# A change to a kernel

A Trainium2 kernel in raw Bass. Each change is traced through the code before it is run; then its result is given, and at the end why.

## The inputs

From the reference program:

~~~python
kernel_name = 'mk_hybrid_d1_jaxref_r8_7b8462'
~~~

The reference program's inputs, by name, type and shape:

~~~text
L0_attn_a_x: float32 [2, 1024, 128]
L0_attn_a_Wq: float32 [128, 1024]
L0_attn_a_Wkv: float32 [128, 128]
L0_attn_a_Wout: float32 [1024, 128]
L0_attn_a_bout: float32 [128]
L0_attn_a_rel_emb: float32 [32, 16]
L0_attn_b_qkv_w: float32 [128, 384]
L0_attn_b_qkv_b: float32 [384]
L0_attn_b_w1_write: float32 [128, 64]
L0_attn_b_w2_write: float32 [128, 64]
L0_attn_b_w1_read: float32 [128, 64]
L0_attn_b_w2_read: float32 [128, 64]
L0_attn_b_kv_geo_w: float32 [128, 256]
L0_attn_b_out_w: float32 [128, 128]
L0_attn_b_out_b: float32 [128]
L0_attn_b_kv_gate: float32 []
L0_attn_b_mem_scale: float32 [16]
L0_attn_b_decay_logits: float32 [16]
L0_ffn_router_w: float32 [128, 8]
L0_ffn_w1: float32 [8, 128, 512]
L0_ffn_b1: float32 [8, 512]
L0_ffn_w2: float32 [8, 512, 128]
L0_ffn_b2: float32 [8, 128]
~~~

## The kernel

This version passes the check below. Parts that the changes do not touch are left out, as marked.

~~~python
import numpy as np
import concourse.bass as bass
from concourse import mybir
from contextlib import ExitStack
F32 = mybir.dt.float32
F32R = mybir.dt.float32r
BF16 = mybir.dt.bfloat16
I32 = mybir.dt.int32
ALU = mybir.AluOpType
ACT = mybir.ActivationFunctionType
AX = mybir.AxisListType
P = 128
BATCH, SEQ, D = 2, 1024, 128
TOK = BATCH * SEQ
TILES = TOK // P
QT = SEQ // P
BANK = 512
BLK = BANK // P
EPS = 1e-5
MASKED = 1e30
A_HEADS, A_DH = 16, 64
# ... lines 22 to 24 left out
B_HEADS, B_DH = 16, 8
GRP = 4
REP = P // (GRP * B_DH)
PAIRS = 21
ROWS = 7 * B_HEADS
E, F, CAP = 8, 512, TOK // 8
FB = F // P
SLOTS = E * CAP
DW = D + 4
class Chain:
    def __init__(self, eng, sem):
        self.eng, self.sem, self.n = eng, sem, 0
    def __call__(self, ins):
        self.n += 1
        ins.then_inc(self.sem, 1)
        self.eng.wait_ge(self.sem, self.n)
class Phase:
    def __init__(self, nc, name):
        self.nc, self.name = nc, name
# ... lines 44 to 46 left out
    def sem(self, name):
        sem = self.ctx.enter_context(self.nc.semaphore(f"{self.name}_{name}"))
        self.used.append(sem)
        return sem
    def psum(self, name, shape):
        return self.ctx.enter_context(self.nc.psum_tensor(f"{self.name}_{name}", shape, F32))
    def sb(self, name, shape, dt=F32):
        return self.ctx.enter_context(self.nc.sbuf_tensor(f"{self.name}_{name}", shape, dt))
    def block(self):
        return self.ctx.enter_context(self.nc.Block())
    def __exit__(self, *a):
# ... lines 58 to 62 left out
            else:
                runs.append(range(n, n + 1))
        for run in runs:
# ... lines 66 to 72 stand in the diff
        self.mean, self.rstd, self.gate = (rows[:, :, D + i] for i in range(1, 4))
# ... lines 74 to 86 stand in the diff
    for i in range(c * BLK):
        nc.tensor.matmul(out, route.ones_bf[:, :], route.mask_bf[:, i:i + 1, :].to_broadcast([P, BLK, E]), start=False, stop=False)
    for s in range(1, BLK):
        ins = nc.tensor.matmul(out[:, s:BLK, :], route.ones_bf[:, :], route.mask_bf[:, c * BLK:(c + 1) * BLK - s, :], start=False, stop=s == BLK - 1)
    return ins
def dispatch(nc, name, X, stats, xn, xnT, ident, router, route, first, xe_dram, sent, loads, out_b=None):
    NC = TILES // BLK
    CHUNKS = range(first, NC)
    with Phase(nc, name) as ph:
        var, rank, best, mask, mask_bf, ex = route.var, route.rank, route.best, route.mask, route.mask_bf, route.ex
        kept, row, m1, m2, m3, m4, found, slot = route.kept, route.row, route.m1, route.m2, route.m3, route.m4, route.found, route.slot
        dev = ph.sb("dev", [P, TILES])
        bank = [ph.psum(f"bank{i}", [P, BANK]) for i in range(NC)]
        logit = [ph.psum(f"logit{i}", [P, BANK // E, E]) for i in range(2)]
        count = [ph.psum(f"count{i}", [P, BANK // E, E]) for i in range(2)]
# ... lines 102 to 108 stand in the diff
        block = ph.block()
        loads(block)
        parts = (range(0, 2 * BLK), range(2 * BLK, TILES)) if first == 0 else tuple(range(c * BLK, (c + 1) * BLK) for c in CHUNKS)
        def nth(c):
            return c - first + 1
        @block.tensor
        def _(pe):
            def turn(c):
                for j in range(BLK):
                    i = c * BLK + j
                    pe.wait_ge(xn_ready, i - first * BLK + 1)
                    ins = nc.tensor.transpose(bank[c][:, j * P:(j + 1) * P], xn[:, i, 0:D], ident[:, :])
                ins.then_inc(turned, 1)
            def logits(c):
                pe.wait_ge(copied, nth(c))
                for i in range(c * BLK, (c + 1) * BLK):
                    at = 1 + (i % QT) * P
                    ins = nc.tensor.matmul(logit[c % 2][:, i, :], xnT[:, i // QT, at:at + P], router[:, :], start=True, stop=True)
                ins.then_inc(routed, 1)
            def counts(c):
                pe.wait_ge(masked, nth(c))
                if c >= first + 2:
                    pe.wait_ge(placed, nth(c) - 2)
                count_places(nc, route, c, count[c % 2][:, 0:BLK, :]).then_inc(counted, 1)
            if first == 0:
                turn(0)
                logits(0)
                counts(0)
                turn(1)
                for c in range(1, NC):
                    logits(c)
# ... lines 140 to 145 stand in the diff
                    for j in range(BLK):
                        ins = nc.tensor.transpose(bank[k][:, j * P:(j + 1) * P], O_all[:, c * BLK + j, :], ident[:, :])
                    ins.then_inc(y_turned, 1)
# ... lines 149 to 158 left out
        def _(act):
            def deviation(k):
                act.wait_ge(var_ready, k + 1)
                rows = slice(parts[k].start, parts[k].stop)
                nc.scalar.activation(dev[:, rows], var[:, rows], ACT.Sqrt).then_inc(dev_ready, 1)
            def copy(c):
                act.wait_ge(turned, nth(c))
                b, at = c // (QT // BLK), 1 + (c % (QT // BLK)) * BANK
                nc.scalar.activation(xnT[:, b, at:at + BANK], bank[c][:, :], ACT.Copy).then_inc(copied, 1)
# ... lines 168 to 174 stand in the diff
                    act.wait_ge(y_turned, k + 1)
                    nc.scalar.activation(oT[k][:, :], bank[k][:, :], ACT.Copy).then_inc(y_moved, 1)
            deviation(0)
            if first:
# ... lines 179 to 187 left out
        def _(dve):
            link = Chain(dve, chain)
            def variance(k):
                for i in parts[k]:
                    ins = nc.vector.bn_aggr(route.moments[:, i, :], stats[:, i, :])
                link(ins)
                rows = slice(parts[k].start, parts[k].stop)
                nc.vector.tensor_scalar(var[:, rows], route.rstd[:, rows], EPS, None, ALU.add).then_inc(var_ready, 1)
            def inverse(k):
                rows = slice(parts[k].start, parts[k].stop)
                dve.wait_ge(dev_ready, k + 1)
                link(nc.vector.reciprocal(route.rstd[:, rows], dev[:, rows]))
            def normal(c):
                for i in range(c * BLK, (c + 1) * BLK):
                    nc.vector.tensor_scalar(xn[:, i, 0:D], X[:, i, :], route.mean[:, i:i + 1], route.rstd[:, i:i + 1],
                                            ALU.subtract, ALU.mult).then_inc(xn_ready, 1)
# ... lines 204 to 215 stand in the diff
                link(nc.vector.tensor_reduce(chunk(m4, c), chunk(ex, c), AX.X, ALU.add))
                link(nc.vector.reciprocal(chunk(m4, c), chunk(m4, c)))
                nc.vector.tensor_tensor(chunk(route.gate, c), chunk(m3, c), chunk(m4, c), ALU.mult)
            def place(c):
# ... lines 220 to 225 left out
                nc.vector.scalar_tensor_tensor(chunk(slot, c), chunk(found, c), -1.0, chunk(route.spare, c), ALU.add, ALU.add).then_inc(placed, 1)
            def add_out(k):
                tiles = slice((first + k) * BLK, (first + k + 1) * BLK)
                dve.wait_ge(y_done, k + 1)
                nc.vector.tensor_tensor(X[:, tiles, :], X[:, tiles, :], bank[k][:, :].rearrange("p (j d) -> p j d", j=BLK), ALU.add).then_inc(summed, 1)
                dve.wait_ge(summed, k + 1)
# ... lines 232 to 238 stand in the diff
            if first == 0:
                inverse(0)
                normal(0)
                variance(1)
# ... lines 243 to 247 left out
                normal(2)
                normal(3)
                for c in range(1, NC):
                    choose(c)
# ... lines 252 to 261 stand in the diff
                    choose(c)
                    weigh(c)
# ... lines 264 to 270 stand in the diff
                send_tiles(nc, range(c * BLK, (c + 1) * BLK), route, xe_dram, sent)
def send_tiles(nc, tiles, route, xe_dram, sent):
# ... lines 273 to 279 stand in the diff
    UNITS = GROUPS * HS
    RING, SLOTS_S, RUN = 4, 3, 3
    QAT, RAT, YAT = 2, 5, 3
# ... lines 283 to 309 left out
    def in_turn(g, j):
        if 0 < g <= GROUPS:
            for i in steps_at(g - 1, j):
                yield "a", (g - 1, i)
                yield "b", (g - 1, i)
            if j == RAT:
                yield "r", g - 1
        if 2 <= g and j == YAT:
# ... lines 318 to 326 stand in the diff
        score = [ph.psum(f"score{i}", [P, 2 * BANK]) for i in range(2)]
        bank = [ph.psum(f"slot{i}", [P, BANK]) for i in range(SLOTS_S)]
        o_ps = ph.psum("o", [P, BANK])
        QS = [QS_0, [ph.sb(f"QS1{c}", [P, BLK, P], F32R) for c in "ab"]]
# ... lines 331 to 333 left out
        R = [ph.sb(f"R{i}", [P, BANK]) for i in range(2)]
        OT = [ph.sb(f"OT{i}", [P, BANK]) for i in range(2)]
        wide = [ph.sb(f"wide{i}", [P, BANK]) for i in range(2)]
        m_far, m_all = ph.sb("m_far", [P, HS]), ph.sb("m_all", [P, HS])
        rowsum, rinv = [ph.sb(f"rowsum{i}", [P, HS]) for i in range(2)], [ph.sb(f"rinv{i}", [P, HS]) for i in range(2)]
        first_done, qk_done, far_done, max_done, exp_done = (ph.sem(n) for n in ("first_done", "qk_done", "far_done", "max_done", "exp_done"))
        slot_filled, moved_a, moved_b = ph.sem("slot_filled"), ph.sem("moved_a"), ph.sem("moved_b")
# ... lines 341 to 346 stand in the diff
        def emptied(u):
            kind, key = kinds[u]
            if kind == "a":
                return moved_a, step_no[key] + 1
            if kind == "b":
                return moved_b, step_no[key] + 1
            if kind == "q":
# ... lines 354 to 360 stand in the diff
                if u >= SLOTS_S:
                    pe.wait_ge(*emptied(u - SLOTS_S))
                return bank[u % SLOTS_S]
            def queries(g):
                b, s = place(g)
                dst = open_slot(slot["q", g])
# ... lines 367 to 371 left out
                ins.then_inc(slot_filled, 1)
# ... lines 373 to 389 left out
            def turn(g, i, half):
                dst = open_slot(slot["ab"[half], (g, i)])
                if i == 0:
                    pe.wait_ge(exp_done, (g + 1) * HS)
                for jj in range(BLK):
                    ins = nc.tensor.transpose(dst[:, jj * P:(jj + 1) * P], probs(g)[:, 2 * jj + half, i * P:(i + 1) * P], ident[:, :])
                ins.then_inc(slot_filled, 1)
# ... lines 397 to 407 left out
            def spread_inverse(g):
                dst = open_slot(slot["r", g])
# ... lines 410 to 413 left out
                ins.then_inc(slot_filled, 1)
            def project(g):
                b, s = place(g)
                dst = open_slot(slot["y", g])
                pe.wait_ge(scaled, g + 1)
                if g == 0:
                    pe.wait_ge(biased, 1)
                for jj in range(BLK):
# ... lines 422 to 427 stand in the diff
                if j == 0 and g >= 2:
                    for i in range((steps(g - 2) - 1) // RUN * RUN, steps(g - 2)):
                        values(g - 2, i)
                if 0 < g <= GROUPS:
# ... lines 432 to 438 left out
                        spread_inverse(g - 1)
                if g >= 2 and j == YAT:
# ... lines 441 to 448 stand in the diff
                b, s = place(g)
                t, nk = g * HS + j, P * steps(g)
# ... lines 451 to 453 left out
                if j == 0 and g in (0, QT):
                    dve.wait_ge(bias_loaded[g // QT], 16)
# ... lines 456 to 477 left out
            def scale_sums(g):
# ... lines 479 to 482 left out
                nc.vector.tensor_tensor(OT[g % 2][:, :], o_ps[:, :], R[g % 2][:, :], ALU.mult).then_inc(scaled, 1)
            def add(g):
                b, s = place(g)
                u = slot["y", g]
                dve.wait_ge(slot_filled, u + 1)
                if s == 0 and tile(g) == 0:
                    dve.wait_ge(biased, b + 1)
                if s:
                    dve.wait_ge(added, g // QT * QT - QT + tile(g) + 1)
                x = X[:, b * QT + tile(g), :]
                nc.vector.tensor_tensor(x, x, bank[u % SLOTS_S][:, 0:P], ALU.add).then_inc(added, 1)
# ... lines 494 to 499 stand in the diff
                if j == 0 and g >= 2:
                    scale_sums(g - 2)
                if 0 < g <= GROUPS:
                    for i in steps_at(g - 1, j):
                        move(g - 1, i)
                    if j == 1:
# ... lines 506 to 511 stand in the diff
                u = slot["q", g]
                act.wait_ge(slot_filled, u + 1)
                if g >= 3:
                    act.wait_ge(queries_ready, 2 * (g - 2))
                nc.scalar.activation(raw[g % 2][:, :], bank[u % SLOTS_S][:, :], ACT.Copy, scale=scale).then_inc(copied, 1)
            def high_queries(g, half):
# ... lines 518 to 521 left out
                nc.scalar.activation(QS[g % 2][half].rearrange("p j q -> p (j q)")[own, :], raw[g % 2][own, :], ACT.Copy).then_inc(high_done, 1)
# ... lines 523 to 543 left out
            for g, j in TICKS:
# ... lines 545 to 551 left out
                        spread_rows(g - 1)
                if g + 1 < GROUPS and j == QAT:
                    copy_queries(g + 1)
# ... lines 555 to 560 stand in the diff
        @block.gpsimd
        def _(pool):
            def split_queries(g):
                for half in range(2):
# ... lines 565 to 568 left out
                    nc.gpsimd.tensor_tensor(q[other, :], raw[g % 2][own, :], q[own, :].bitcast(F32), ALU.subtract).then_inc(queries_ready, 1)
                pool.wait_ge(queries_ready, 2 * g)
            def widen(g):
                pool.wait_ge(inverted, g + 1)
                if g >= 2:
                    pool.wait_ge(slot_filled, slot["r", g - 2] + 1)
# ... lines 575 to 578 left out
            copies(pool, "bias", 0)
            for g in range(GROUPS):
                widen(g)
# ... lines 582 to 587 stand in the diff
                    copies(pool, "bias", 1)
                if g == 3:
                    copies(pool, "lines")
def attention_b(nc, name, QS4, KS4, V9, O_all, ident, hmask, ones_r, later, cols, bias_out, X, stats, w_out, xn, xnT, router, route, keep):
    NG = B_HEADS // GRP
    HALF = BANK // P
    S_STEPS = tuple((qt, c) for qt in range(QT) for c in range(1 + qt // HALF))
    T_STEPS = tuple((c, kt) for c in range(SEQ // BANK) for kt in range((c + 1) * HALF))
    PER = len(S_STEPS)
    GROUPS = BATCH * NG
# ... lines 598 to 600 left out
    RING, SLOTS_S = 4, 3
# ... lines 602 to 632 left out
    slot, opened, by_other = {}, 0, {}
# ... lines 634 to 638 left out
        for kind, k in (("max", turns_max(n)), ("out", turns_out(n))) + BESIDE.get(n, ()):
# ... lines 640 to 644 left out
    with Phase(nc, name) as ph:
        st = ph.psum("st", [P, GRP, BANK])
        bank = [ph.psum(f"slot{i}", [P, BANK]) for i in range(SLOTS_S)]
# ... lines 648 to 652 left out
        both = ph.sb("both", [P, GRP, HALF])
# ... lines 654 to 656 left out
        slot_filled, slot_free = ph.sem("slot_filled"), ph.sem("slot_free")
        joined, high, max_ready = ph.sem("joined"), ph.sem("high"), ph.sem("max_ready")
        shift_ready = ph.sem("shift_ready")
        st_done, exp_done, masked = ph.sem("st_done"), ph.sem("exp_done"), ph.sem("masked")
        pv_done, out_ready, inverted = ph.sem("pv_done"), ph.sem("out_ready"), ph.sem("inverted")
        oT = [xnT[:, 1, 1 + i * BANK:1 + (i + 1) * BANK] for i in range(2)]
        half, slope = ph.sb("half", [P, QT]), ph.sb("slope", [P, QT])
        x_biased, oT_ready, summed, var_ready, guessed = (ph.sem(n) for n in ("x_biased", "oT_ready", "summed", "var_ready", "guessed"))
        xn_ready, xnT_ready, ranked, exped, marked, placed, chain = (ph.sem(n) for n in ("xn_ready", "xnT_ready", "ranked", "exped", "marked", "placed", "chain"))
# ... lines 666 to 679 left out
        def place(m):
            G = m // PER
# ... lines 682 to 684 left out
            def open_slot(u):
                if u >= SLOTS_S:
                    pe.wait_ge(*emptied(u - SLOTS_S))
                return bank[u % SLOTS_S]
# ... lines 689 to 698 left out
            def turn_normal(c):
                pe.wait_ge(xn_ready, c + 1)
                turn(slot["xt", c], xn[:, c * BLK:(c + 1) * BLK, 0:D])
            def logits(c):
                dst = open_slot(slot["logit", c])
                pe.wait_ge(xnT_ready, c + 1)
                for j in range(BLK):
                    at = 1 + c * BANK + j * P
                    ins = nc.tensor.matmul(dst[:, j * E:(j + 1) * E], xnT[:, 0, at:at + P], router[:, :], start=True, stop=True)
                ins.then_inc(slot_filled, 1)
            def counts(c):
                dst = open_slot(slot["count", c])
                pe.wait_ge(marked, c + 1)
                count_places(nc, route, c, dst[:, 0:BLK * E].rearrange("p (t e) -> p t e", e=E)).then_inc(slot_filled, 1)
# ... lines 713 to 760 left out
            def turn(u, blocks):
                dst = open_slot(u)
                for j in range(HALF):
                    ins = nc.tensor.transpose(dst[:, j * P:(j + 1) * P], blocks[:, j, :], ident[:, :])
                ins.then_inc(slot_filled, 1)
# ... lines 766 to 793 left out
        def _(dve):
# ... lines 795 to 808 left out
            def finish_max(m):
                half = half_of(m)
                G = m // PER
                h = halves_before[m]
                dve.wait_ge(*emptied(slot["s", m, GRP - 1]))
                found = least[G % 2][:, 0, :, half * HALF:(half + 1) * HALF]
                if half:
                    nc.vector.tensor_tensor(both[:, :, :], found, least[G % 2][:, 1, :, HALF:], ALU.min).then_inc(joined, 1)
                    dve.wait_ge(joined, G + 1)
                    found = both[:, :, :]
                found = found.rearrange("p a q -> p q a")
                dst = cols[G % 2][:, half * HALF:(half + 1) * HALF, :].rearrange("p q (a r) -> p q a r", a=GRP)
# ... lines 821 to 832 left out
            def normalize(k):
# ... lines 834 to 837 left out
                got = bank[u % SLOTS_S][:, :].rearrange("p (j a r) -> p j a r", j=HALF, a=GRP)
# ... lines 839 to 842 left out
                dst = O_all[:, at:at + HALF, g * GRP * B_DH:(g + 1) * GRP * B_DH].rearrange("p j (a d) -> p j a d", a=GRP)
# ... lines 844 to 846 left out
            def add_out(c):
# ... lines 848 to 856 left out
            def variance():
                for i in range(QT):
                    ins = nc.vector.bn_aggr(route.moments[:, i, :], stats[:, i, :])
                link(ins)
                nc.vector.memset(half[:, :], -0.5)
                nc.vector.tensor_scalar(route.token[:, :], route.spare[:, :], -(SLOTS + 1.0), None, ALU.add)
                nc.vector.tensor_scalar(route.var[:, 0:QT], route.rstd[:, 0:QT], EPS, None, ALU.add).then_inc(var_ready, 1)
            def inverse():
                r = route.rstd[:, 0:QT]
                dve.wait_ge(guessed, 1)
                for _ in range(2):
                    link(nc.vector.tensor_tensor(slope[:, :], r, route.var[:, 0:QT], ALU.mult))
                    link(nc.vector.scalar_tensor_tensor(slope[:, :], slope[:, :], -0.5, r, ALU.mult, ALU.mult))
                    link(nc.vector.scalar_tensor_tensor(r, slope[:, :], 1.5, r, ALU.add, ALU.mult))
            def normal(c):
                for i in range(c * BLK, (c + 1) * BLK):
                    ins = nc.vector.tensor_scalar(xn[:, i, 0:D], X[:, i, :], route.mean[:, i:i + 1], route.rstd[:, i:i + 1], ALU.subtract, ALU.mult)
                ins.then_inc(xn_ready, 1)
            def choose(c):
                u = slot["logit", c]
                got = bank[u % SLOTS_S][:, 0:BLK * E].rearrange("p (t e) -> p t e", e=E)
# ... lines 878 to 889 stand in the diff
                kept, row, total = chunk(route.kept, c), chunk(route.row, c), chunk(route.m4, c)
                dve.wait_ge(exped, c + 1)
                nc.vector.tensor_reduce(chunk(route.m3, c), chunk(route.ex, c), AX.X, ALU.max)
                link(nc.vector.tensor_reduce(total, chunk(route.ex, c), AX.X, ALU.add))
                link(nc.vector.reciprocal(total, total))
                nc.vector.tensor_tensor(chunk(route.gate, c), chunk(route.m3, c), total, ALU.mult)
                dve.wait_ge(slot_filled, u + 1)
# ... lines 897 to 926 left out
        def _(act):
# ... lines 928 to 934 left out
            for n in range(0, STEPS + 1):
# ... lines 936 to 944 left out
                for kind, c in BESIDE.get(n, ()):
                    if kind in ("ot", "xt"):
                        u = slot[kind, c]
                        act.wait_ge(slot_filled, u + 1)
                        dst = oT[c][:, :] if kind == "ot" else xnT[:, 0, 1 + c * BANK:1 + (c + 1) * BANK]
# ... lines 950 to 954 left out
        def _(sp):
# ... lines 956 to 958 left out
        def _(pool):
# ... lines 960 to 985 left out
def opening(nc, t, X, token, xn, xnT, tab, col, wkv, rel, g_sb, by_dist_dram, bias_near, upper_bf, ones_bf, KH, KL, Vd, wqa, raw, QS,
            wq_loaded, expand, expanded, load_bias):
    NC = TILES // BLK
    ident = col["ident"]
    lo, hi = COLS["bucket"]
    with Phase(nc, "open") as ph:
        stats, mv = ph.sb("stats", [P, TILES, 6]), ph.sb("mv", [P, TILES, 2])
        var, dev, rstd = ph.sb("var", [P, TILES]), ph.sb("dev", [P, TILES]), ph.sb("rstd", [P, TILES])
        g_ps = ph.psum("g", [P, BANK])
        bank = [ph.psum(f"bank{i}", [P, BANK]) for i in range(2)]
# ... lines 996 to 1001 left out
        chain, var_ready, dev_ready = ph.sem("chain"), ph.sem("var_ready"), ph.sem("dev_ready")
        xn_ready, turned, copied = ph.sem("xn_ready"), ph.sem("turned"), ph.sem("copied")
# ... lines 1004 to 1039 left out
            def turn(c):
                if c >= 2:
                    pe.wait_ge(copied, c - 1)
                for j in range(BLK):
                    i = c * BLK + j
                    pe.wait_ge(xn_ready, i + 1)
                    ins = nc.tensor.transpose(bank[c % 2][:, j * P:(j + 1) * P], xn[:, i, 0:D], ident[:, :])
                ins.then_inc(turned, 1)
# ... lines 1048 to 1127 left out
            def inverse(b):
                dve.wait_ge(dev_ready, b + 1)
                link(nc.vector.reciprocal(rstd[:, tiles(b)], dev[:, tiles(b)]))
            def normal(c):
                for i in range(c * BLK, (c + 1) * BLK):
                    nc.vector.tensor_scalar(xn[:, i, 0:D], X[:, i, :], mv[:, i, 0:1], rstd[:, i:i + 1],
                                            ALU.subtract, ALU.mult).then_inc(xn_ready, 1)
# ... lines 1135 to 1161 left out
            nc.vector.tensor_scalar(xn[:, :, D].bitcast(I32), col["spare"], -1.0, None, ALU.add)
            nc.vector.tensor_copy(token, col["token"])
            nc.vector.tensor_copy(ones_bf[:, :], col["ones"])
def experts(nc, name, route, b1T, w1, w2, b2, weights, sent, xe_dram, ident, stored, keep, rows_out, last_row, fetch):
    with Phase(nc, name) as ph:
        RING = 2
# ... lines 1168 to 1176 left out
        relu_act, relu_dve, y_done, biased, ye_ready = (ph.sem(n) for n in ("relu_act", "relu_dve", "y_done", "biased", "ye_ready"))
# ... lines 1178 to 1203 left out
            def turn(e):
                if e >= RING:
                    pe.wait_ge(xeT_ready, e - RING + 1)
                for c in range(2):
                    pe.wait_ge(normed, 2 * e + c + 1)
                    ins = nc.tensor.transpose(t_ps[e % RING][:, c * P:(c + 1) * P], xen[e % RING][:, c, :], ident[:, :])
                ins.then_inc(turned, 1)
# ... lines 1211 to 1264 left out
            def normal(e):
                dve.wait_ge(xe_ready[e], 16)
                if e >= RING:
                    dve.wait_ge(turned, e - RING + 1)
                for c in range(2):
                    x = xe[:, 2 * e + c, :]
                    nc.vector.tensor_scalar(xen[e % RING][:, c, :], x[:, 0:D], x[:, D + 1:D + 2], x[:, D + 2:D + 3],
                                            ALU.subtract, ALU.mult).then_inc(normed, 1)
# ... lines 1273 to 1322 left out
        bank = [ph.psum(f"bank{i}", [P, BANK]) for i in range(NB)]
        acc, flip = ph.psum("acc", [P, BANK]), ph.psum("flip", [P, BATCH, BLK, 64])
        g_done, g_moved, chain = ph.sem("g_done"), ph.sem("g_moved"), ph.sem("chain")
# ... lines 1326 to 1332 left out
        var, dev, rstd = ph.sb("var", [P, TILES]), ph.sb("dev", [P, TILES]), ph.sb("rstd", [P, TILES])
        var_ready, dev_ready = ph.sem("var_ready"), ph.sem("dev_ready")
        xn_ready, x_turned, copied = ph.sem("xn_ready"), ph.sem("x_turned"), ph.sem("copied")
# ... lines 1336 to 1340 left out
        key = [L_room[:, (2 * NK + i) * D:(2 * NK + i + 1) * D].rearrange("p (h d) -> p h d", h=H) for i in range(NK)]
# ... lines 1342 to 1582 left out
            def variance(b):
                for i in range(b * QT, (b + 1) * QT):
                    ins = nc.vector.bn_aggr(mv[:, i, :], stats[:, i, :])
                link(ins)
                tiles = slice(b * QT, (b + 1) * QT)
                nc.vector.tensor_scalar(var[:, tiles], mv[:, tiles, 1], EPS, None, ALU.add).then_inc(var_ready, 1)
            def inverse(b):
                tiles = slice(b * QT, (b + 1) * QT)
                dve.wait_ge(dev_ready, b + 1)
                link(nc.vector.reciprocal(rstd[:, tiles], dev[:, tiles]))
            def normal(c):
                for i in range(c * BLK, (c + 1) * BLK):
                    nc.vector.tensor_scalar(xn[:, i, 0:D], X[:, i, :], mv[:, i, 0:1], rstd[:, i:i + 1],
                                            ALU.subtract, ALU.mult).then_inc(xn_ready, 1)
# ... lines 1597 to 1664 left out
            def weigh(b):
                dve.wait_ge(scaled_read, b + 1)
                dve.wait_ge(flipped, b + 1)
                nc.vector.tensor_tensor(z[:, b * QT:(b + 1) * QT, :].rearrange("p (c j) h -> p c j h", c=2),
                                        flip[:, b, :, :].rearrange("p j (c k) -> p c j k", c=2)[:, :, :, 0:H],
                                        inv[:, b, 1, :, :].rearrange("p (c j) h -> p c j h", c=2), ALU.mult).then_inc(nz, 1)
# ... lines 1671 to 1750 left out
COLS, at = {}, 0
for key, width in (("ident", P), ("upper", P), ("ones", P), ("window", P), ("prio", TILES * E), ("spare_e", TILES * E),
                   ("spare", TILES), ("token", TILES), ("sel", 3 * 32), ("hmask", GRP), ("qscale", 2), ("bucket", BIAS_M)):
# ... lines 1754 to 1766 left out
    put("prio", np.tile(E - np.arange(E), (P, TILES)))
# ... lines 1768 to 1795 left out
def build(nc, t, out):
    ctx = ExitStack()
    with ctx:
        def sb(name, shape, dt=F32):
            return ctx.enter_context(nc.sbuf_tensor(name, shape, dt))
        def dram(name, shape):
            return nc.dram_tensor(name, shape, F32, kind="Internal")
        rows, xn, xnT = sb("rows", [P, TILES, DW]), sb("xn", [P, TILES, DW]), sb("xnT", [P, BATCH, SEQ + 1])
        X = rows[:, :, 0:D]
        tab = sb("tab", [P, TABLE_W])
        col = {k: tab[:, lo:hi] for k, (lo, hi) in COLS.items()}
        ident = col["ident"]
        upper_bf, ones_bf = sb("upper_bf", [P, P], BF16), sb("ones_bf", [P, P], BF16)
        wkv = sb("wkv", [P, 2, 2, A_DH])
        woa, bouta = sb("woa", [P, A_HEADS * A_DH // P, D]), sb("bouta", [P, D])
        router, b1T = sb("router", [P, E]), sb("b1T", [P, FB, E])
# ... lines 1812 to 1816 left out
        slot = sb("slot", [P, TILES], I32)
        stats = sb("stats", [P, TILES, 6])
        bias_dram = dram("bias_by_query_and_key", [A_HEADS * P, BIAS_W])
        by_dist_dram = dram("bias_by_distance", [B_HEADS, BIAS_M])
        xe_dram, moved = [dram(f"to_experts{k}", [SLOTS + TOK, DW]) for k in range(2)], dram("moved", [SLOTS + TOK, D])
        def row(a, n, offset=0):
            return bass.AP(tensor=a.tensor, offset=offset, ap=[[0, P], [1, n]])
        attn = ExitStack()
        KH, KL = (attn.enter_context(nc.sbuf_tensor(n, [P, TOK], F32R)) for n in ("KH", "KL"))
        Vd = attn.enter_context(nc.sbuf_tensor("Vd", [P, TILES, P], F32))
        wqa = attn.enter_context(nc.sbuf_tensor("wqa", [P, A_HEADS * A_DH], F32))
        bias_near = attn.enter_context(nc.sbuf_tensor("bias_near", [P, A_HEADS, BANK], F32))
        ph = attn.enter_context(Phase(nc, "setup"))
        rel = ph.sb("rel", [BUCKETS + 1, A_HEADS])
        g_sb = ph.sb("g_sb", [A_HEADS, BIAS_M])
        zfill, late, small, out_loaded = (ph.sem(n) for n in ("zfill", "late", "small", "out_loaded"))
        wq_loaded, bias_loaded = ph.sem("wq_loaded"), [ph.sem(f"bias_loaded{i}") for i in range(2)]
        expanded = [ph.sem(f"expanded{i}") for i in range(2)]
        biased, cleared = ph.sem("biased"), ph.sem("cleared")
        LATE = 8 + 4
        routing = ctx.enter_context(Phase(nc, "routing"))
        sent, stored = ([routing.sem(f"{n}{k}") for k in range(2)] for n in ("sent", "stored"))
# ... lines 1839 to 1853 left out
        def last_loads(block, first_batch_done):
            @block.sync
            def _(sp):
# ... lines 1857 to 1886 left out
        def copies(pool, what, b=None):
# ... lines 1888 to 1908 left out
                pool.wait_ge(cleared, 8)
        raw_0 = attn.enter_context(nc.sbuf_tensor("raw_0", [P, BANK], F32))
# ... lines 1911 to 1918 stand in the diff
                weights = [w.sem(f"expert{e}") for e in range(E)]
                def loads(block):
                    @block.sync
                    def _(sp):
                        for e in range(E):
                            sp.dma_start(w1[:, e, :], t["w1"][e]).then_inc(weights[e], 16)
                            sp.dma_start(w2[:, e, :, :], t["w2"][e].rearrange("(f p) d -> p f d", p=P)).then_inc(weights[e], 16)
                            sp.dma_start(b2[:, e, :], row(t["b2"], D, e * D)).then_inc(weights[e], 16)
# ... lines 1927 to 1938 stand in the diff
            later = a.enter_context(nc.sbuf_tensor("later", [P, BANK], F32))
            cols = [a.enter_context(nc.sbuf_tensor(f"cols{i}", [P, QT, P], F32)) for i in range(2)]
            QS4 = a.enter_context(nc.sbuf_tensor("QS4", [P, B_HEADS // GRP, TOK], F32R))
            with nc.sbuf_tensor("q_rest", [P, B_HEADS // GRP, TOK], F32) as q_rest:
                pass
            KS4 = a.enter_context(nc.sbuf_tensor("KS4", [P, B_HEADS // GRP, TOK], F32R))
            room = a.enter_context(nc.sbuf_tensor("room", [P, 2 * TILES * PAIRS * B_HEADS], F32))
# ... lines 1946 to 1959 left out
def kernel(**inputs):
# ... lines 1961 to 1964 left out
    for name, a in list(inputs.items()) + [("table", tables())]:
        a = np.ascontiguousarray(a).reshape(np.shape(a) or (1,))
        key = f"in_{name}_dram"
# ... lines 1968 to 1976 left out
~~~

## The check

Each version is built for the chip and then run in the instruction-level simulator with its race detector on. The run must end, and the outputs must be finite and agree with the reference within bounds. A version can fail by a data race, a semaphore race, a deadlock, NaN or inf, wrong values, a read of memory that it has not written, or a refusal by the build. The simulator fills memory that was never written with NaN and refuses most reads of bytes that still belong to an earlier tile. The race detector takes semaphore waits and drains, with what follows from them, as order. Queue order serves between TensorE's matmuls and transposes, except in the row-tile case below; on another engine it does not order a compute instruction's write after an earlier compute instruction's read, whatever the distance. It also counts as data races, when nothing orders them, two engines on one PSUM bank and 32-partition quadrant, reads included; two matmuls from different row tiles of one tiling mode into one bank and quadrant; and two Pool instructions in which different Q7 cores both read or both write the same 16 partitions, the cores being counted from each operand's start partition. A wait on an engine's compute instruction covers its earlier compute instructions. Most reads of SBUF or PSUM bytes last written under another tensor's name are refused, padding included.

## Change 1, to the kernel above

~~~diff
--- before.py
+++ after.py
@@ -66,7 +66,7 @@
             self.nc.sync.sem_clear(run)
         return out
 class Routing:
-    def __init__(self, room, consts, slot, rows):
+    def __init__(self, room, consts, slot, rows, mask_bf):
         self.upper, self.ones_bf, self.prio, self.spare_e, self.spare = consts
         self.slot, self.rows = slot, rows
         self.token, self.moments = rows[:, :, D].bitcast(I32), rows[:, :, D + 1:D + 3]
@@ -74,13 +74,12 @@
         TE = TILES * E
         self.rank, self.best, self.mask, self.kept, self.row, self.ex = (room[:, i * TE:(i + 1) * TE].rearrange("p (t e) -> p t e", e=E)
                                                                          for i in range(6))
+        self.mask_bf = mask_bf
         at = 6 * TE
-        self.mask_bf = room[:, at:at + TE // 2].bitcast(BF16).rearrange("p (t e) -> p t e", e=E)
-        at += TE // 2
         self.var, self.m1, self.m2, self.m3, self.m4, self.found = (room[:, at + i * TILES:at + (i + 1) * TILES] for i in range(6))
 def chunk(x, c):
     return x[:, c * BLK:(c + 1) * BLK]
-def wide(x):
+def wide_e(x):
     return x.unsqueeze(2).to_broadcast([P, BLK, E])
 def count_places(nc, route, c, out):
     nc.tensor.matmul(out, route.upper[:, :], chunk(route.mask_bf, c), start=True, stop=False)
@@ -102,7 +101,7 @@
         chain, var_ready, dev_ready = ph.sem("chain"), ph.sem("var_ready"), ph.sem("dev_ready")
         xn_ready, turned, copied, routed = ph.sem("xn_ready"), ph.sem("turned"), ph.sem("copied"), ph.sem("routed")
         masked, counted, placed, ranked, exped = (ph.sem(n) for n in ("masked", "counted", "placed", "ranked", "exped"))
-        if first:
+        if out_b is not None:
             oT = [xnT[:, 0, 1 + i * BANK:1 + (i + 1) * BANK] for i in range(NC - first)]
             y_turned, y_moved, y_done, summed, warm = (ph.sem(n) for n in ("y_turned", "y_moved", "y_done", "summed", "warm"))
             warmth = ph.sb("warmth", [P, 1])
@@ -140,6 +139,13 @@
                     if c + 1 < NC:
                         turn(c + 1)
                     counts(c)
+            elif out_b is None:
+                turn(first)
+                logits(first)
+                turn(first + 1)
+                counts(first)
+                logits(first + 1)
+                counts(first + 1)
             else:
                 w_out, O_all = out_b, xn[:, :, 0:D]
                 for k, c in enumerate(CHUNKS):
@@ -168,7 +174,7 @@
             def exponential(c):
                 act.wait_ge(ranked, nth(c))
                 nc.scalar.activation(chunk(ex, c), chunk(rank, c), ACT.Exp).then_inc(exped, 1)
-            if first:
+            if out_b is not None:
                 act.wait_ge(warm, 1)
                 nc.scalar.activation(warmth[:, :], warmth[:, :], ACT.Sqrt)
                 for k in range(NC - first):
@@ -204,12 +210,12 @@
             def choose(c):
                 dve.wait_ge(routed, nth(c))
                 link(nc.vector.tensor_reduce(chunk(m1, c), chunk(logit[c % 2], c), AX.X, ALU.max))
-                nc.vector.tensor_tensor(chunk(rank, c), chunk(logit[c % 2], c), wide(chunk(m1, c)), ALU.subtract).then_inc(ranked, 1)
+                nc.vector.tensor_tensor(chunk(rank, c), chunk(logit[c % 2], c), wide_e(chunk(m1, c)), ALU.subtract).then_inc(ranked, 1)
                 dve.wait_ge(ranked, nth(c))
                 link(nc.vector.scalar_tensor_tensor(chunk(best, c), chunk(rank, c), 0.0, chunk(route.prio, c), ALU.is_equal, ALU.mult))
                 link(nc.vector.tensor_reduce(chunk(m2, c), chunk(best, c), AX.X, ALU.max))
-                nc.vector.tensor_tensor(chunk(mask_bf, c), chunk(best, c), wide(chunk(m2, c)), ALU.is_equal).then_inc(masked, 1)
-                link(nc.vector.tensor_tensor(chunk(mask, c), chunk(best, c), wide(chunk(m2, c)), ALU.is_equal))
+                nc.vector.tensor_tensor(chunk(mask_bf, c), chunk(best, c), wide_e(chunk(m2, c)), ALU.is_equal).then_inc(masked, 1)
+                link(nc.vector.tensor_tensor(chunk(mask, c), chunk(best, c), wide_e(chunk(m2, c)), ALU.is_equal))
             def weigh(c):
                 dve.wait_ge(exped, nth(c))
                 nc.vector.tensor_reduce(chunk(m3, c), chunk(ex, c), AX.X, ALU.max)
@@ -232,7 +238,7 @@
                 for i in range(tiles.start, tiles.stop):
                     ins = nc.vector.bn_stats(stats[:, i, :], X[:, i, :])
                 link(ins)
-            if first:
+            if out_b is not None:
                 nc.vector.memset(warmth[:, :], 1.0).then_inc(warm, 1)
                 add_out(0)
             variance(0)
@@ -252,10 +258,13 @@
                     weigh(c)
                     place(c)
             else:
+                if out_b is None:
+                    variance(1)
                 inverse(0)
                 normal(first)
-                add_out(1)
-                variance(1)
+                if out_b is not None:
+                    add_out(1)
+                    variance(1)
                 inverse(1)
                 normal(first + 1)
                 for c in CHUNKS:
@@ -264,7 +273,7 @@
                     place(c)
         @block.gpsimd
         def _(pool):
-            if first:
+            if out_b is not None:
                 send_tiles(nc, range(0, first * BLK), route, xe_dram, sent)
             for c in CHUNKS:
                 pool.wait_ge(placed, nth(c))
@@ -273,7 +282,7 @@
     for i in tiles:
         nc.gpsimd.indirect_dma_start(out=xe_dram[:, :], out_offset=bass.IndirectOffsetOnAxis(ap=route.slot[:, i:i + 1], axis=0),
                                      in_=route.rows[:, i, :], in_offset=None).then_inc(sent, 16)
-def attention_a(nc, name, xnT, wq, KH, KL, Vd, bias_near, woa, X, stats, ident, raw_0, QS_0, bias_loaded, biased, copies, beside):
+def attention_a(nc, name, xnT, wq, KH, KL, Vd, bias_near, woa, X, stats, ident, raw_0, QS_0, bias_loaded, biased, copies, beside, xn, router, route, xe_dram, sent, loaded):
     HS = 8
     SETS = BATCH * A_HEADS // HS
     GROUPS = SETS * QT
@@ -318,9 +327,12 @@
             yield "y", g - 2
         if g + 1 < GROUPS and j == QAT:
             yield "q", g + 1
+    G0 = GROUPS // 2 + 2
+    EARLY = {(G0 + 1, 5): ("xt", 0), (G0 + 2, 1): ("logit", 0), (G0 + 2, 3): ("xt", 1), (G0 + 2, 6): ("logit", 1),
+             (G0 + 3, 1): ("count", 0), (G0 + 3, 5): ("count", 1)}
     slot, kinds = {}, []
     for t in TICKS:
-        for kind, key in in_turn(*t):
+        for kind, key in list(in_turn(*t)) + ([EARLY[t]] if t in EARLY else []):
             slot[kind, key] = len(kinds)
             kinds.append((kind, key))
     with Phase(nc, name) as ph:
@@ -341,6 +353,9 @@
         copied, high_done, queries_ready = ph.sem("copied"), ph.sem("high_done"), ph.sem("queries_ready")
         inverted, widened, spread = (ph.sem(n) for n in ("inverted", "widened", "spread"))
         summed, scaled, added = (ph.sem(n) for n in ("summed", "scaled", "added"))
+        half_power, slope = ph.sb("half_power", [P, QT]), ph.sb("slope", [P, QT])
+        var_ready, guessed, xn_ready, xnT_ready = (ph.sem(n) for n in ("var_ready", "guessed", "xn_ready", "xnT_ready"))
+        ranked, exped, marked, placed, chain = (ph.sem(n) for n in ("ranked", "exped", "marked", "placed", "chain"))
         block = ph.block()
         def probs(g):
             return prob[g % 2]
@@ -354,7 +369,9 @@
                 return copied, key
             if kind == "r":
                 return spread, key + 1
-            return added, key + 1
+            if kind == "y":
+                return added, key + 1
+            return {"xt": xnT_ready, "logit": ranked, "count": placed}[kind], key + 1
         @block.tensor
         def _(pe):
             def open_slot(u):
@@ -422,6 +439,26 @@
                     ins = nc.tensor.matmul(dst[:, 0:P], OT[g % 2][:, jj * P:(jj + 1) * P], woa[:, s * BLK + jj, :],
                                            start=jj == 0, stop=jj == BLK - 1)
                 ins.then_inc(slot_filled, 1)
+            def turn_normal(c):
+                dst = open_slot(slot["xt", c])
+                pe.wait_ge(xn_ready, (c + 1) * BLK)
+                for i in range(BLK):
+                    ins = nc.tensor.transpose(dst[:, i * P:(i + 1) * P], xn[:, c * BLK + i, 0:D], ident[:, :])
+                ins.then_inc(slot_filled, 1)
+            def logits(c):
+                dst = open_slot(slot["logit", c])
+                pe.wait_ge(xnT_ready, c + 1)
+                if c == 0:
+                    loaded(pe)
+                for i in range(BLK):
+                    at = 1 + c * BANK + i * P
+                    ins = nc.tensor.matmul(dst[:, i * E:(i + 1) * E], xnT[:, 0, at:at + P], router[:, :], start=True, stop=True)
+                ins.then_inc(slot_filled, 1)
+            def counts(c):
+                dst = open_slot(slot["count", c])
+                pe.wait_ge(marked, c + 1)
+                count_places(nc, route, c, dst[:, 0:BLK * E].rearrange("p (t e) -> p t e", e=E)).then_inc(slot_filled, 1)
+            route_products = {"xt": turn_normal, "logit": logits, "count": counts}
             for g, j in TICKS:
                 if g < GROUPS:
                     scores(g, j)
@@ -441,8 +478,12 @@
                     project(g - 2)
                 if g + 1 < GROUPS and j == QAT:
                     queries(g + 1)
+                if (g, j) in EARLY:
+                    kind, c = EARLY[g, j]
+                    route_products[kind](c)
         @block.vector
         def _(dve):
+            link = Chain(dve, chain)
             far_no = {t: i for i, t in enumerate(t for t in range(UNITS) if near_cols(t // HS) < P * steps(t // HS))}
             two_no = {t: i for i, t in enumerate(t for t in range(UNITS) if P * steps(t // HS) > BANK)}
             def row_max(g, j):
@@ -494,6 +535,55 @@
                 if s:
                     dve.wait_ge(added, g + 1)
                     nc.vector.bn_stats(stats[:, b * QT + tile(g), :], x)
+            def variance():
+                dve.wait_ge(added, GROUPS // 2)
+                for i in range(QT):
+                    ins = nc.vector.bn_aggr(route.moments[:, i, :], stats[:, i, :])
+                link(ins)
+                nc.vector.memset(half_power[:, :], -0.5)
+                nc.vector.tensor_scalar(route.var[:, 0:QT], route.rstd[:, 0:QT], EPS, None, ALU.add).then_inc(var_ready, 1)
+            def inverse():
+                r = route.rstd[:, 0:QT]
+                dve.wait_ge(guessed, 1)
+                for _ in range(2):
+                    link(nc.vector.tensor_tensor(slope[:, :], r, route.var[:, 0:QT], ALU.mult))
+                    link(nc.vector.scalar_tensor_tensor(slope[:, :], slope[:, :], -0.5, r, ALU.mult, ALU.mult))
+                    link(nc.vector.scalar_tensor_tensor(r, slope[:, :], 1.5, r, ALU.add, ALU.mult))
+            def normal(i):
+                if i == 0:
+                    loaded(dve)
+                nc.vector.tensor_scalar(xn[:, i, 0:D], X[:, i, :], route.mean[:, i:i + 1], route.rstd[:, i:i + 1],
+                                        ALU.subtract, ALU.mult).then_inc(xn_ready, 1)
+            def choose(c):
+                u = slot["logit", c]
+                got = bank[u % SLOTS_S][:, 0:BLK * E].rearrange("p (t e) -> p t e", e=E)
+                rank, best = chunk(route.rank, c), chunk(route.best, c)
+                dve.wait_ge(slot_filled, u + 1)
+                link(nc.vector.tensor_reduce(chunk(route.m1, c), got, AX.X, ALU.max))
+                nc.vector.tensor_tensor(rank, got, wide_e(chunk(route.m1, c)), ALU.subtract).then_inc(ranked, 1)
+                dve.wait_ge(ranked, c + 1)
+                link(nc.vector.scalar_tensor_tensor(best, rank, 0.0, chunk(route.prio, c), ALU.is_equal, ALU.mult))
+                link(nc.vector.tensor_reduce(chunk(route.m2, c), best, AX.X, ALU.max))
+                nc.vector.tensor_tensor(chunk(route.mask_bf, c), best, wide_e(chunk(route.m2, c)), ALU.is_equal).then_inc(marked, 1)
+                link(nc.vector.tensor_tensor(chunk(route.mask, c), best, wide_e(chunk(route.m2, c)), ALU.is_equal))
+            def weigh(c):
+                total = chunk(route.m4, c)
+                dve.wait_ge(exped, c + 1)
+                nc.vector.tensor_reduce(chunk(route.m3, c), chunk(route.ex, c), AX.X, ALU.max)
+                link(nc.vector.tensor_reduce(total, chunk(route.ex, c), AX.X, ALU.add))
+                link(nc.vector.reciprocal(total, total))
+                nc.vector.tensor_tensor(chunk(route.gate, c), chunk(route.m3, c), total, ALU.mult)
+            def place_tokens(c):
+                u = slot["count", c]
+                got = bank[u % SLOTS_S][:, 0:BLK * E].rearrange("p (t e) -> p t e", e=E)
+                kept, row = chunk(route.kept, c), chunk(route.row, c)
+                dve.wait_ge(slot_filled, u + 1)
+                nc.vector.scalar_tensor_tensor(kept, got, float(CAP), chunk(route.mask, c), ALU.is_le, ALU.mult)
+                link(nc.vector.tensor_tensor(row, got, chunk(route.spare_e, c), ALU.subtract))
+                link(nc.vector.tensor_tensor(row, row, kept, ALU.mult))
+                link(nc.vector.tensor_reduce(chunk(route.found, c), row, AX.X, ALU.add))
+                nc.vector.scalar_tensor_tensor(chunk(route.slot, c), chunk(route.found, c), -1.0, chunk(route.spare, c), ALU.add, ALU.add
+                                               ).then_inc(placed, 1)
             for g, j in TICKS:
                 if g < GROUPS:
                     row_max(g, j)
@@ -506,6 +596,19 @@
                         invert(g - 1)
                 if g >= 2 and j == YAT:
                     add(g - 2)
+                if (g, j) == (G0, 1):
+                    variance()
+                if (g, j) == (G0, 6):
+                    inverse()
+                if g == G0 + 1:
+                    normal(j)
+                if (g, j) in EARLY:
+                    kind, c = EARLY[g, j]
+                    if kind == "logit":
+                        choose(c)
+                    if kind == "count":
+                        weigh(c)
+                        place_tokens(c)
         @block.scalar
         def _(act):
             def copy_queries(g):
@@ -555,6 +658,15 @@
                 for half in range(2):
                     if g + 1 < GROUPS and j == QAT + 1 + half:
                         high_queries(g + 1, half)
+                if (g, j) in EARLY:
+                    kind, c = EARLY[g, j]
+                    if kind == "xt":
+                        u = slot["xt", c]
+                        act.wait_ge(slot_filled, u + 1)
+                        nc.scalar.activation(xnT[:, 0, 1 + c * BANK:1 + (c + 1) * BANK], bank[u % SLOTS_S][:, :], ACT.Copy).then_inc(xnT_ready, 1)
+                    if kind == "count":
+                        act.wait_ge(ranked, c + 1)
+                        nc.scalar.activation(chunk(route.ex, c), chunk(route.rank, c), ACT.Exp).then_inc(exped, 1)
         def first_batch_done(sp):
             sp.wait_ge(added, GROUPS // 2)
         beside(block, first_batch_done)
@@ -582,6 +694,15 @@
                 if g + 2 < GROUPS:
                     pool.wait_ge(widened, g + 1)
                     split_queries(g + 2)
+                if g == G0 - 1:
+                    pool.wait_ge(var_ready, 1)
+                    nc.gpsimd.tensor_tensor(route.rstd[:, 0:QT], route.var[:, 0:QT], half_power[:, :], ALU.pow).then_inc(guessed, 1)
+                if G0 + 4 <= g < G0 + 8:
+                    at = 2 * (g - G0 - 4)
+                    if at == 0:
+                        pool.wait_ge(placed, QT // BLK)
+                    send_tiles(nc, range(at, at + 2), route, xe_dram, sent)
+                    pool.wait_ge(sent, 16 * (at + 2))
                 if g == 0:
                     copies(pool, "weights")
                 if g == 2:
@@ -878,12 +999,12 @@
                 rank, best = chunk(route.rank, c), chunk(route.best, c)
                 dve.wait_ge(slot_filled, u + 1)
                 link(nc.vector.tensor_reduce(chunk(route.m1, c), got, AX.X, ALU.max))
-                nc.vector.tensor_tensor(rank, got, wide(chunk(route.m1, c)), ALU.subtract).then_inc(ranked, 1)
+                nc.vector.tensor_tensor(rank, got, wide_e(chunk(route.m1, c)), ALU.subtract).then_inc(ranked, 1)
                 dve.wait_ge(ranked, c + 1)
                 link(nc.vector.scalar_tensor_tensor(best, rank, 0.0, chunk(route.prio, c), ALU.is_equal, ALU.mult))
                 link(nc.vector.tensor_reduce(chunk(route.m2, c), best, AX.X, ALU.max))
-                nc.vector.tensor_tensor(chunk(route.mask_bf, c), best, wide(chunk(route.m2, c)), ALU.is_equal).then_inc(marked, 1)
-                link(nc.vector.tensor_tensor(chunk(route.mask, c), best, wide(chunk(route.m2, c)), ALU.is_equal))
+                nc.vector.tensor_tensor(chunk(route.mask_bf, c), best, wide_e(chunk(route.m2, c)), ALU.is_equal).then_inc(marked, 1)
+                link(nc.vector.tensor_tensor(chunk(route.mask, c), best, wide_e(chunk(route.m2, c)), ALU.is_equal))
             def place_tokens(c):
                 u = slot["count", c]
                 got = bank[u % SLOTS_S][:, 0:BLK * E].rearrange("p (t e) -> p t e", e=E)
@@ -1911,8 +2032,6 @@
         QS_0 = [attn.enter_context(nc.sbuf_tensor(f"QS_0{c}", [P, BLK, P], F32R)) for c in "ab"]
         opening(nc, t, X, rows[:, :, D].bitcast(I32), xn, xnT, tab, col, wkv, rel, g_sb, by_dist_dram, bias_near, upper_bf, ones_bf, KH, KL, Vd, wqa, raw_0, QS_0,
                 wq_loaded, expand, expanded, load_bias)
-        consts = (upper_bf, ones_bf) + tuple(col[k].rearrange("p (t e) -> p t e", t=TILES) for k in ("prio", "spare_e")) + (col["spare"],)
-        route = Routing(woa[:, :, :].rearrange("p j d -> p (j d)"), consts, slot, rows)
         def moe(name, k, first, rows_out, last_row=None, fetch=None, out_b=None):
             with Phase(nc, name + "_weights") as w:
                 w1, w2, b2 = w.sb("w1", [P, E, F]), w.sb("w2", [P, E, FB, D]), w.sb("b2", [P, E, D])
@@ -1927,12 +2046,20 @@
                 dispatch(nc, name + "_ln", X, stats, xn, xnT, ident, router, route, first, xe_dram[k], sent[k], loads, out_b)
                 experts(nc, name + "_experts", route, b1T, w1, w2, b2, weights, sent[k], xe_dram[k], ident, stored[k],
                         lambda sp: keep_rows(sp, k, 1), rows_out, last_row, fetch)
+        mask_bf = wkv[:, 0, 0, :].bitcast(BF16).rearrange("p (t e) -> p t e", e=E)
+        consts = (upper_bf, ones_bf) + tuple(col[k].rearrange("p (t e) -> p t e", t=TILES) for k in ("prio", "spare_e")) + (col["spare"],)
+        route = Routing(woa[:, :, :].rearrange("p j d -> p (j d)"), consts, slot, rows, mask_bf)
+        route_0 = Routing(Vd[:, 0:QT, :].rearrange("p t d -> p (t d)"), consts, slot, rows, mask_bf)
+        def loaded(engine):
+            engine.wait_ge(zfill, 32)
+            engine.wait_ge(late, 16 * LATE)
         with attn:
-            attention_a(nc, "attn_a", xnT, wqa, KH, KL, Vd, bias_near, woa, X, stats, ident, raw_0, QS_0, bias_loaded, biased, copies, last_loads)
+            attention_a(nc, "attn_a", xnT, wqa, KH, KL, Vd, bias_near, woa, X, stats, ident, raw_0, QS_0, bias_loaded, biased, copies, last_loads,
+                        xn, router, route_0, xe_dram[0], sent[0], loaded)
         def fetch(sp):
             for c in range(TILES // BLK):
                 sp.dma_start(X[:, c * BLK:(c + 1) * BLK, :], by_row[:, c * BLK:(c + 1) * BLK, :]).then_inc(fetched[c], 16)
-        moe("moe1", 0, 0, moved[:, :], fetch=fetch)
+        moe("moe1", 0, QT // BLK, moved[:, :], fetch=fetch)
         with ExitStack() as a:
             gate_b = a.enter_context(nc.sbuf_tensor("gate_b", [P, TILES, B_HEADS], F32))
             ones_r = a.enter_context(nc.sbuf_tensor("ones_r", [P, P], F32R))
~~~

### Trace

1. Hunks in order.
   - `Routing` takes `mask_bf` from outside, and `room` shrinks by TE // 2 words. The global `wide` becomes `wide_e`.
   - `dispatch`: four tests of `first` become tests of `out_b is not None`. PE gains a branch for `first` nonzero with no `out_b`. DVE may run `variance(1)` early. Pool skips the early send.
   - `attention_a`: `EARLY` adds six users of the three-bank `bank` ring, and there are nine new semaphores plus `half_power` and `slope`. PE, DVE, ACT and Pool gain routing work for chunks 0 and 1.
   - `attention_b`: rename only.
   - `build`: `mask_bf` goes in `wkv`, `route` in `woa`, `route_0` in `Vd[:, 0:QT, :]`. `loaded` is new, and `moe1` starts at chunk 2.

2. Sizes. TE = 16 * 8 = 128. A room needs 6*128 + 6*16 = 864 words; `woa` has 8*128 = 1024 and `Vd[:, 0:QT, :]` 8*128 = 1024. `wkv[:, 0, 0, :]` is 64 fp32, or 128 bf16, shaped [P, 16, 8], which fits exactly. New SBUF is 64 bytes a partition. PSUM stays 4 + 3 + 1 = 8 banks. In `attention_a` the local `wide` is a list, while all new calls use `wide_e`.

3. May `route_0` overwrite batch 0 of `Vd`? SETS = 4, GROUPS = 32, G0 = 18. Groups 0 to 15 are batch 0. `add(15)` runs at tick (17, 3) and waits for the slot of `project(15)`, which PE issues after `values(15, ...)`. `variance` runs at (18, 1) behind `dve.wait_ge(added, GROUPS // 2)`, so the batch 0 reads of V are complete before the first write, to `route.var`. Every route field is written before it is read, and under the name `Vd`.

4. Is `bn_stats` of group 15 complete before `bn_aggr`? It carries no increment, and the wait on `added` at 16 covers only the add in front of it. VectorE needs a wait or an explicit drain here, since the race detector takes semaphore waits and drains, with what follows from them, as order, and the Trainium skill's Vector engine page says its automatic DRAIN does not make a read-after-write safe. Later maxima supply one. `row_max(17, 4)` is issued after `bn_stats`; the `score` ring makes the scores of (18, 0) follow the exponential of (17, 4), hence that maximum; and `row_max(18, 0)`, before `variance`, needs those scores. The deciding waits are in left-out lines. The ring's allocation is visible, and the printed structure shows no hole.

5. Statistics. `bn_aggr` is linked, then come the memset and the add of EPS, whose `var_ready` covers both. Pool waits `var_ready` and computes pow into `route.rstd`; DVE waits `guessed` before `inverse`. Each of the six Newton instructions is linked, so `slope` and `r` never meet an unfinished neighbour. Both pow operands and the output are SBUF fp32, legal for Pool.

6. Does Pool's pow collide with cross-core work? `split_queries(19)` moves between `own` and `other` halves, so different cores touch the same partitions. It ends in `pool.wait_ge(queries_ready, 2 * g)`, 38, before pow. After pow, `widen(18)` waits `inverted` 19, set at (19, 1), after DVE's `inverse` at (18, 6) has waited on pow. Both sides are ordered.

7. Can that Pool wait deadlock? At g = 17 Pool runs `widen(17)`, using the inverse from (18, 1); then `split_queries(19)`, fed by (18, 2) to (18, 4); then waits `var_ready` from (18, 1). DVE asks for `guessed` only at (18, 6). No cycle.

8. `normal(j)` runs on ticks (19, 0) to (19, 7), adding 8 to `xn_ready`. `loaded(dve)` stands before the first write to `xn`. PE waits 4 at (19, 5) and 8 at (20, 3). The `late` and `zfill` issuers are in left-out lines; the visible wait handed to SP beside them, `added` at 16, is met before group 19.

9. `xnT[:, 0]` is written by ACT at (19, 5) and (20, 3). Its last batch 0 query reader is `queries(15)` at (14, 2), and ACT's `slot_filled` wait follows later PE work. Batch 1 queries read the other half.

10. Ring order. In `kinds` the early user is appended after `in_turn`, and PE issues it after turns, `r`, `y` and `q`, so numbers match `slot_filled`. Release signals are `xnT_ready`, `ranked`, `placed`, each c + 1. `ranked` follows the linked reduce and is the last logit read. `placed` follows the linked `row` subtraction, covering the unlinked `kept` read. No bank is rewritten under a reader.

11. Waits at (20, 1): `logits(0)` needs ACT's copy from (19, 5), and `choose(0)` needs those logits. At (21, 1): `counts(0)` needs `marked` 1 from (20, 1); `weigh(0)` needs ACT's Exp, which needs `ranked` 1. DVE has already issued that tick's maximum, moves and inverse. Chunk 1 at (20, 6) and (21, 5) repeats this. Everything points backwards.

12. Matmul flags: four logits matmuls with start write disjoint columns and never accumulate. `count_places` starts once over all 32 columns and then adds, for c = 1 reading `mask_bf` chunk 0, written by (20, 1).

13. Sends: Pool at g = 22 waits `placed` 2, then sends pairs at 0, 2, 4, 6, waiting `sent` 32, 64, 96, 128. `gate`, mean and `rstd` precede `placed`. Batch 1 adds touch other tiles of `rows`. `zfill` is covered through DVE's wait in `loaded`.

14. `moe1` with first = 2: parts are tiles 8-11 and 12-15. PE runs turn 2, logits 2, turn 3, counts 2, logits 3, counts 3. DVE runs both variances, inverse 0, normal 2, inverse 1, normal 3, then choose/weigh/place. `turn(3)` needs `xn_ready` 8, which waits only on deviations. `counts(2)` needs `masked` 1 after logits 2. `oT`, `warm` and `y_*` are used only under `out_b`. ACT's order under `if first:` is left out; copies before or between exponentials both drain.

15. What crosses from `route_0` to `route`? `count_places` for c = 2 reads `mask_bf` chunks 0 and 1, which both objects share in `wkv`; `slot` and `rows` are shared too. All other fields are read at their own chunk. `sent` reaches 128 + 128 = 256, the former total. For `moe2`, `out_b` is set, so its old path is unchanged.

16. Weighing: no printed line gives a fault. The riskiest new access is `route_0` over live `Vd`, closed by `dve.wait_ge(added, GROUPS // 2)`. What remains is the unseen `late`/`zfill` issue and step 4's transitive order. The forecast is a pass.

Verdict before the run: it passes the check (chance of passing: 77 in 100).

### Result

The version passed the check. It also gave the right result on a Trainium2 chip.

## Why change 1 passed

A near version failed with a data race:

~~~text
RaceCondition: Serialization hazard (Pool instruction with Q7 core 4 reading SBUF partitions 64-79 then Pool instruction with Q7 core 0 reading SBUF partitions 64-79): the earlier instruction completes at semaphore $111 >= 32 and engine Pool has only waited for $111 >= 0 when the current instruction issues; two Q7 cores both reading, or both writing, the same 16 SBUF partitions at the same time can corrupt data and hang the Pool engine (seen on trn2 hardware). Make the Pool engine wait for the earlier instruction's completion before it issues the current one.
Earlier instruction:
[cut]
~~~

From that version to this one:

~~~diff
--- before.py
+++ after.py
@@ -703,4 +703,5 @@
                         pool.wait_ge(placed, QT // BLK)
                     send_tiles(nc, range(at, at + 2), route, xe_dram, sent)
+                    pool.wait_ge(sent, 16 * (at + 2))
                 if g == 0:
                     copies(pool, "weights")
~~~

The riskiest place is the new send in the middle of Pool's loop. `send_tiles(nc, range(at, at + 2), route, xe_dram, sent)` reads slots from partition 0 over all 128, so core 4 serves partitions 64-79. Pool's later work includes `split_queries`, whose `raw[g % 2][own, :]` and `q[own, :]` are slices. Its `own` lines are left out, but if `own` starts at partition 64, core 0 serves 64-79.

The rule comes from the check and the message: two Q7 cores must not both read the same 16 partitions at one time, with cores counted from each operand's start. Pool must therefore wait for the earlier instruction's completion.

The near version lacked `pool.wait_ge(sent, 16 * (at + 2))`. Its message says the earlier instruction completes at 32 while Pool "has only waited for $111 >= 0". The first pair has at = 0 and two increments of 16, so 32 is the second send. $111 is likely `sent[0]` and the later instruction likely a `split_queries` subtract; the message is cut before it names them.

The added wait asks for 32, 64, 96 and 128 at g = 22 to 25, so each pair is complete before the next `widen` and `split_queries`. Inside a pair both sends start at partition 0, so each core keeps its own partitions.

The trace in hindsight. The forecast was right, but the deciding risk was not named. Step 13 listed `sent` 32, 64, 96, 128 correctly without saying what the waits prevent. Step 6 tested the cross-core hazard only around the pow, and step 16 ranked `route_0` over `Vd` as riskiest.

Step 3 is false in "Every route field is written before it is read, and under the name `Vd`": `mask_bf` lies in `wkv`, and mean, `rstd`, `gate` and `token` lie in `rows`, as step 15 partly says.

Steps 4, 8 and 14 rested on left-out lines: the max waits, the `late` and `zfill` issuers, and ACT's order. The simulator pass settles those doubts for the checker; the correct chip result shows no harm in that run.

To carry over. When indirect DMAs issued from Pool are moved between Pool compute instructions on partition slices, compare the Q7 core that serves each 16 partitions on both sides, counted from each operand's start. Find the completion wait that separates them.
